# Graph network layers with message passing, hops and edge-scored aggregation

A Trainium2 kernel in raw Bass, and a series of changes to it. Each change is traced through the code, then its result is given.

The kernel runs graph layers over edges that are sorted into `NG` groups of `G = 8` tiles, each of 128 edges. SP and GpSimd move rows by plain, gather and scatter DMAs. The tensor queue multiplies one-hot matrices with gathered rows, the scalar queue moves PSUM results, and the vector queue builds the one-hots, accumulates, and normalises. In the last phase each group passes through `first_layer`, an `h1` layer, an `h2` layer and the `W3t` matmuls into `ps[4]`; the resulting `esc` scales the rows in `gat`, which `segment_edges` then sums. The buffers `h1r`, `h2r`, `esc` and `ps[4]` are single, so counting semaphores between the queues decide when the next group may overwrite them.

## The inputs

The reference program's inputs, by name, type and shape:

~~~text
x: float32 [6250, 64]
src: int32 [206250]
dst: int32 [206250]
edge_attr_8: float32 [206250, 8]
edge_type_16: int32 [206250]
edge_weight: float32 [206250]
L0_gnn_basis_msg_wt: float32 [64, 64, 16]
L0_gnn_basis_msg_bias: float32 [64, 16]
L0_gnn_basis_self_wt: float32 [64, 64, 16]
L0_gnn_basis_self_bias: float32 [64, 16]
L0_gnn_lin_comb: float32 [1, 16]
L1_gnn_weight: float32 [16, 64, 64]
L3_gnn_W_src: float32 [64, 64]
L3_gnn_b_src: float32 [64]
L3_gnn_W_tgt: float32 [64, 64]
L3_gnn_b_tgt: float32 [64]
L3_gnn_W_edge: float32 [64, 8]
L3_gnn_b_edge: float32 [64]
L3_gnn_W1: float32 [64, 192]
L3_gnn_b1: float32 [64]
L3_gnn_W2: float32 [32, 64]
L3_gnn_b2: float32 [32]
L3_gnn_W3: float32 [1, 32]
L3_gnn_b3: float32 [1]
~~~

## The kernel

This version passes the check below. Parts that the changes do not touch are left out, as marked.

~~~python
from contextlib import ExitStack
import concourse.bass as bass
from concourse import mybir
F32 = mybir.dt.float32
I32 = mybir.dt.int32
I16 = mybir.dt.int16
ALU = mybir.AluOpType
ACT = mybir.ActivationFunctionType
AX = mybir.AxisListType
P = 128
LN_EPS = 1e-5
L2_EPS = 1e-12
NEG_SLOPE = 0.01
G = 8
R = 4
def gnn_kernel(nc, x, src, dst, edge_attr, etype, eweight, msg_wt, msg_b, self_wt, self_b, lin, rel_w,
               W_src, b_src, W_tgt, b_tgt, W_edge, b_edge, W1, b1, W2, b2, W3, b3, out):
    N, D = x.shape
    E = src.shape[0]
    EA = edge_attr.shape[1]
    NREL = rel_w.shape[0]
    NBASE = msg_wt.shape[2]
    H2 = W2.shape[0]
    NODE_BLOCKS = -(-N // P)
    BG = 4
    NJ = -(-NODE_BLOCKS // BG)
    NB = NJ * BG
    NP = NB * P
    TILES = -(-E // P)
    assert NJ % 2 == 1 and NJ >= 5
    NC = -(-(TILES + NODE_BLOCKS - 1) // P)
    STEPS = NC * P
    assert STEPS % (G * R) == 0 and D == 64 and G * EA == 64 and H2 == 32
    NG = STEPS // G
    PAD_DST = NODE_BLOCKS * P - 1
    assert PAD_DST >= N
    DA = D + 1
    NH = 3
    assert NC % 2 == 1 and NC >= 5
    assert NB * P + P < 2 ** 15
    LN_SPLIT = 2 * BG
    RW = (4 + EA) * P + 1
    NT = G
    ACC_ROWS = NP + P
    EDGE = 2
    with ExitStack() as ctx:
        def sb(name, shape, dt=F32):
            return ctx.enter_context(nc.sbuf_tensor(name, shape, dt))
        def sem(name):
            return ctx.enter_context(nc.semaphore(name))
        def dram(name, shape, dt=F32):
            return nc.dram_tensor(name, shape, dt).ap()
# ... lines 53 to 62 left out
        X = sb("X", [P, NB * D])
        H = sb("H", [P, NB * DA])
        TMP = sb("TMP", [P, NB * D])
        AG = sb("AG", [P, NB * D])
# ... lines 67 to 81 left out
        S = sb("S", [P, 2, G, P])
        ST = sb("ST", [P, 2, G, P])
# ... lines 84 to 94 left out
        TO = sb("TO", [P, BG * NREL * D])
        HS = sb("HS", [P, 2, BG * DA])
        HT = sb("HT", [DA, 2, BG * P])
# ... lines 98 to 107 left out
        WR = sb("WR", [D, NREL * D])
# ... lines 109 to 145 left out
        ps = [ctx.enter_context(nc.psum_tensor(f"ps{i}", [P, 512], F32)) for i in range(8)]
        SEMS = """src_rows gathers_begun turns_begun zero_ok pool_const const_ok edges_in lin_in w_in w0_ok rel_in mlp_in mlp_const mlp_T mlp_Tc
# ... lines 148 to 162 left out
        FULL = E // STEPS
        REST = E - FULL * STEPS
        NFULL = N // P
        PZ = next(u for u in range(1, 64) if ACC_ROWS % (P * u) == 0 and ACC_ROWS // (P * u) <= G)
        NREST = N - NFULL * P
        TF = E // P
        EREST = (E - TF * P) * EA
        assert 0 < EREST and STEPS - TF - 1 <= P and P * EA <= 2 * G * D
        def wait(eng, semaphore, value):
            if not isinstance(value, int) or value > 0:
                eng.wait_ge(semaphore, value)
        def turns(eng, n, body):
            body(0)
            with eng.Fori(1, n - 1) as i:
                body(i)
            body(n - 1)
        def column_turns(eng, body):
            body(0, 0)
            with eng.Fori(0, (NC - 3) // 2) as i:
                for h in range(2):
                    body(i * 2 + (h + 1), 1 - h)
            body(NC - 2, 1)
            body(NC - 1, 0)
        @block.sync
        def _(sp):
# ... lines 188 to 219 left out
            sp.wait_ge(s_["tiles_ok"], 1)
            sp.dma_start(start_d.rearrange("(p c) -> p c", c=NC), start[:]).then_inc(s_["start_out"], 16)
            sp.dma_start(rec_d.rearrange("(p c) j -> p c j", c=NC)[:, :, RW - 1:RW], q[:].bitcast(I32).rearrange("p (c u) -> p c u", u=1),
                         allow_slow_non_contiguous=True).then_inc(s_["rec_out"], 16)
            sp.wait_ge(s_["start_out"], 16)
            sp.dma_start(startB, start_d.rearrange("(u s) -> u s", u=1).to_broadcast([P, STEPS])).then_inc(s_["start_in"], 16)
            def tables(n, tab, width):
                hb = BG // 2
                def group(j):
                    for h in range(2):
                        sp.wait_ge(s_["proj_mv"], (n * NJ + j) * BG + (h + 1) * hb)
                        if not isinstance(j, int):
                            sp.sem_inc(s_["turns_begun"], 1)
                        sp.dma_start(tab.rearrange("(p b) f -> p b f", p=P)[:, bass.ds(j * BG + h * hb, hb), :],
                                     TO[:, h * hb * width:(h + 1) * hb * width].rearrange("p (b f) -> p b f", f=width)).then_inc(tab_out[h], 16)
                turns(sp, NJ, group)
            tables(0, tab0, D)
            with sp.Fori(0, NC) as c:
# ... lines 238 to 242 left out
                sp.dma_start(attr_s[bass.ds(c * (P // G), P // G), :, :].rearrange("g p m -> p g m"),
                             eo.rearrange("p (g m) -> p g m", m=G * EA)).then_inc(s_["attr_out"], 16)
            sp.wait_ge(s_["stair_out"], 48 * NC)
            sp.wait_ge(s_["attr_out"], 16 * NC)
            sp.dma_start(blkR[:], blk_d.rearrange("(u s) -> u s", u=1)).then_inc(s_["blk_in"], 16)
            for k in range(G):
# ... lines 249 to 260 left out
                def rows(i):
                    for r in range(R):
                        g = i * R + r
                        wait(sp, s_["hop_M"], m * NG + g - R + 1)
                        for t, tab in enumerate((rel_d, src_d)):
                            sp.dma_start(raw[:, r, t, :], tab[bass.ds(g * G, G), :].rearrange("(u k) e -> u (k e)", u=1)
                                         .to_broadcast([P, G * P])).then_inc(rows_in[r], 16)
# ... lines 268 to 278 left out
            def edge_rows(i):
                for r in range(R):
                    g = i * R + r
                    wait(sp, s_["ST_ok"], g - R + 1)
                    sp.dma_start(raw[:, r, 0, :], rel_d[bass.ds(g * G, G), :].rearrange("(u k) e -> u (k e)", u=1)
                                 .to_broadcast([P, G * P])).then_inc(rows_in[r], 16)
                    wait(sp, s_["aT_ps"], g - R + 1)
                    sp.dma_start(attrG[:, r, :], attr_s[bass.ds(g, 1), :, :].rearrange("g p m -> (g p) m")).then_inc(attr_in[r], 16)
# ... lines 287 to 293 left out
        @block.gpsimd
        def _(pool):
            pool.iota(iotaI[:], [[1, P]], base=0, channel_multiplier=0).then_inc(s_["pool_const"], 1)
            pool.iota(iotaPi[:], [[0, 1]], base=0, channel_multiplier=1).then_inc(s_["pool_const"], 1)
            pool.memset(ident[:], 0.0).then_inc(s_["pool_const"], 1)
            pool.memset(lower[:], 1.0).then_inc(s_["pool_const"], 1)
            pool.wait_ge(s_["pool_const"], 4)
            pool.affine_select(out=ident[:], in_=ident[:], compare_op=ALU.not_equal, fill=1.0, base=0,
                               pattern=[[-1, P]], channel_multiplier=1).then_inc(s_["pool_const"], 1)
            pool.affine_select(out=lower[:], in_=lower[:], compare_op=ALU.is_gt, fill=0.0, base=0,
                               pattern=[[1, P]], channel_multiplier=-1).then_inc(s_["pool_const"], 1)
            pool.iota(tile_i[:], [[P, NC]], base=0, channel_multiplier=1).then_inc(s_["pool_const"], 1)
            pool.wait_ge(s_["rec_out"], 16 * 9)
            def records(c, h):
                pool.wait_ge(s_["tcol_ok"], c + 1)
                if not isinstance(c, int):
                    pool.sem_inc(s_["gathers_begun"], 1)
                pool.indirect_dma_start(rec_buf[h][:, 0:RW].bitcast(I32), None, rec_d,
                                        bass.IndirectOffsetOnAxis(ap=tcol[:, h:h + 1], axis=0)).then_inc(stair_g[h], 16)
            column_turns(pool, records)
            def gathers(n, table, width):
                with pool.Fori(0, NG // R) as i:
                    for r in range(R):
                        pool.wait_ge(s_["idx_ok"], i * R + n * NG + r + 1)
                        pool.sem_inc(s_["gathers_begun"], 1)
                        for k in range(G):
                            pool.indirect_dma_start(gat[:, r, k * width:(k + 1) * width], None, table,
                                                    bass.IndirectOffsetOnAxis(ap=idx[:, r, k:k + 1], axis=0)).then_inc(gather_ok[r], 16)
            for h in range(2):
                pool.wait_ge(tab_out[h], 16 * NJ)
            pool.wait_ge(s_["attr_out"], 16 * NC)
            gathers(0, tab0, D)
            for h in range(2):
                pool.wait_ge(tab_out[h], 32 * NJ)
            gathers(1, tab1.rearrange("n (r f) -> (n r) f", f=D), D)
            pool.wait_ge(s_["tabs_zero"], 16 * NH * NT)
            for m in range(NH):
                def scatters(i):
                    for r in range(R):
                        g = i * R + r
                        pool.wait_ge(s_["rows_ok"], m * NG + g + 1)
                        if not isinstance(g, int):
                            pool.sem_inc(s_["gathers_begun"], 1)
                        for k in range(G):
                            if k % (G // 2) == 0:
                                h = k // (G // 2)
                                wait(pool, scat_ok[h], (m * NG + g) * 16 * (G // 2))
                                if not isinstance(g, int):
                                    pool.sem_inc(s_["gathers_begun"], 1)
                            pool.indirect_dma_start(acc_d[m][k], bass.IndirectOffsetOnAxis(ap=idx[:, r, k:k + 1], axis=0),
                                                    gat[:, r, k * D:(k + 1) * D], None, compute_op=ALU.add).then_inc(scat_ok[k // (G // 2)], 16)
                turns(pool, NG // R, scatters)
            for h in range(2):
                pool.wait_ge(tab_out[h], 48 * NJ)
            gathers(EDGE, tab3, 2 * D)
        @block.scalar
        def _(act):
            parts = [0]
            def std(b0, b1):
                parts[0] += 1
                act.wait_ge(s_["ln_var"], parts[0])
                act.activation(s3[:, b0:b1], s2[:, b0:b1], ACT.Sqrt).then_inc(s_["ln_std"], 1)
# ... lines 356 to 359 left out
            act.copy(W2t[:], ps[1][:, 0:2 * H2])
            act.copy(W3t[:], ps[1][0:2 * H2, P:P + 2]).then_inc(s_["mlp_Tc"], 2)
            act.wait_ge(s_["mlp_mm"], 1)
            act.wait_ge(s_["zero_ok"], 2)
# ... lines 364 to 366 left out
            def turn(n, ln_parts):
                def stage(j, q):
                    wait(act, s_["hT_ps"], n * NJ + j - 1)
                    act.copy(HS[:, q, :], H[:, bass.ds(j * (BG * DA), BG * DA)]).then_inc(s_["hs_ok"], 1)
                    act.wait_ge(s_["hT_ps"], n * NJ + j + 1)
                    wait(act, s_["proj_ps"], (n * NJ + j - 1) * BG)
                    act.copy(HT[:, q, :], ps[q][0:DA, :]).then_inc(s_["ht_ok"], 1)
                def move(j):
                    for b in range(BG):
# ... lines 376 to 380 left out
                        if n == 0:
                            act.copy(TO[:, b * D:(b + 1) * D], ps[bank][:, 0:D])
                            ins = act.copy(AG[:, block_cols], ps[bank][:, D:2 * D])
                        elif n == 1:
                            act.copy(TO[:, b * NREL * D:b * NREL * D + 512], ps[bank][:])
                            ins = act.copy(TO[:, b * NREL * D + 512:(b + 1) * NREL * D], ps[bank + 1][:])
                        else:
                            act.copy(TO[:, b * 2 * D:(b + 1) * 2 * D], ps[bank][:, 0:2 * D])
                            act.copy(TMP[:, block_cols], ps[bank][:, 2 * D:3 * D])
                            ins = act.copy(AG[:, block_cols], ps[bank][:, 3 * D:4 * D])
                        ins.then_inc(s_["proj_mv"], 1)
                act.wait_ge(s_["ln_ok"], ln_parts - 1)
                stage(0, 0)
# ... lines 394 to 406 left out
            def attributes(c):
                act.wait_ge(s_["stair_T"], c + 1)
                wait(act, s_["attr_out"], c * 16)
                for hb in range(2):
                    o = eo.rearrange("p (s a) -> p a s", a=EA)[:, 4 * hb:4 * hb + 4, :]
                    ins = act.copy(o, ps[5 + hb][:].rearrange("p (a s) -> p a s", a=4))
                ins.then_inc(s_["stair_e"], 1)
            turns(act, NC, attributes)
            def indices(n, table):
                with act.Fori(0, NG // R) as i:
                    for r in range(R):
                        act.wait_ge(s_["mm_ok"], i * R + n * NG + r + 1)
                        act.copy(idx[:, r, :], table[:, bass.ds(i * (R * G) + r * G, G)]).then_inc(s_["idx_ok"], 1)
# ... lines 420 to 428 left out
                def out_rows(i):
                    for r in range(R):
                        g = i * R + r
                        act.wait_ge(s_["sum_ps"], m * NG + g + 1)
                        for h in range(2):
                            wait(act, scat_ok[h], (m * NG + g - R + 1) * 16 * (G // 2))
                        act.copy(idx[:, r, :], rowT[:, bass.ds(g * G, G)])
                        act.copy(gat[:, r, 0:G * D], ps[2 + r % 2][:]).then_inc(s_["rows_ok"], 1)
# ... lines 437 to 442 left out
            def attr_turn(g, h):
                act.wait_ge(s_["aT_ps"], g + 1)
                act.copy(attrT[:, h, :], ps[5 * h][0:G * EA, 0:P]).then_inc(s_["aT_ok"], 1)
            def edges(i):
                for r in range(R):
                    g = i * R + r
                    if not (isinstance(g, int) and g >= NG - 2):
                        attr_turn(g + 2, r % 2)
                    act.wait_ge(s_["h1_ps"], g + 1)
                    act.activation(h1[:], ps[2][:], ACT.Identity, bias=b1c[:, 0:1]).then_inc(s_["h1_sb"], 1)
                    act.wait_ge(s_["h2_ps"], g + 1)
                    act.activation(h2[:], ps[3][0:2 * H2, :], ACT.Identity, bias=b2c[:, 0:1]).then_inc(s_["h2_sb"], 1)
                    q = (r - 1) % R
                    if isinstance(g, int) and (g == 0 or g - 1 + R >= NG):
                        continue
                    act.wait_ge(s_["mm_ok"], g + (EDGE * NG + R))
                    act.copy(idx[:, q, :], srcT[:, bass.ds((g + (R - 1)) * G, G)]).then_inc(s_["idx_ok"], 1)
# ... lines 460 to 463 left out
        def _(pe):
# ... lines 465 to 476 left out
            pe.matmul(ps[3][:, 0:1], W1t[:, 2 * D:4 * D], be[:], start=True, stop=True)
            pe.matmul(ps[3][0:EA, D:2 * D], Ae[:], W1t[:, 2 * D:3 * D], start=True, stop=True).then_inc(s_["mlp_mm"], 1)
            pe.wait_ge(s_["base_mm"], 1)
            pe.matmul(ps[7][:, 0:1], lower[:], tot[:], start=True, stop=True).then_inc(s_["base_mm"], 1)
            def project(n, w, width, k):
                def turn(j, q):
                    pe.wait_ge(s_["hs_ok"], n * NJ + j + 1)
                    wait(pe, s_["ht_ok"], n * NJ + j - 1)
                    for b in range(BG):
                        ins = pe.transpose(ps[q][0:DA, b * P:(b + 1) * P], HS[:, q, b * DA:(b + 1) * DA], ident[:])
                    ins.then_inc(s_["hT_ps"], 1)
                def products(j, q):
                    pe.wait_ge(s_["ht_ok"], n * NJ + j + 1)
                    for b in range(BG):
                        bank = 2 + 2 * (b % 2)
                        wait(pe, s_["proj_mv"], (n * NJ + j) * BG + b - 1)
                        for w0 in range(0, width, 512):
                            c = min(512, width - w0)
                            ins = pe.matmul(ps[bank + w0 // 512][:, 0:c], HT[0:k, q, b * P:(b + 1) * P], w[0:k, w0:w0 + c],
                                            start=True, stop=True)
                        ins.then_inc(s_["proj_ps"], 1)
                turn(0, 0)
                for j in (0, 1):
# ... lines 500 to 506 left out
            def segment(n):
                def groups(i):
                    for r in range(R):
                        pe.wait_ge(gather_ok[r], i * (16 * G) + (n * (NG // R) + 1) * 16 * G)
                        pe.wait_ge(s_["S_ok"], i * R + n * NG + r + 1)
                        wait(pe, s_["acc_ok"], (i * R + n * NG + r - 1) * G)
                        for k in range(G):
                            ins = pe.matmul(ps[6 + r % 2][:, k * D:(k + 1) * D], S[:, r % 2, k, :], gat[:, r, k * D:(k + 1) * D],
                                            start=True, stop=True)
                        ins.then_inc(s_["mm_ok"], 1)
                turns(pe, NG // R, groups)
            pe.wait_ge(s_["mlp_c"], 3)
# ... lines 519 to 521 left out
            def columns(c, h):
                pe.wait_ge(s_["stair_f"], c + 1)
                for f in range(4):
                    src_ap = fld[:, f * P:(f + 1) * P] if f != 2 else rec_buf[h][:, 2 * P:3 * P]
                    pe.transpose(ps[4][:, f * P:(f + 1) * P], src_ap, ident[:])
                wait(pe, s_["stair_e"], c)
                for a in range(EA):
                    ins = pe.transpose(ps[5 + a // 4][:, (a % 4) * P:(a % 4 + 1) * P],
                                       rec_buf[h][:, 4 * P:(4 + EA) * P].rearrange("p (e a) -> p a e", a=EA)[:, a, :], ident[:])
                ins.then_inc(s_["stair_T"], 1)
            column_turns(pe, columns)
            pe.wait_ge(s_["stair_e"], NC)
            pe.wait_ge(s_["stair_done"], 1)
            segment(0)
# ... lines 536 to 539 left out
            def spread(bank, g, h, attributes):
                pe.reg_load(regs, blkR[0:1, bass.ds(g * G, G)])
                cols = [pe.snap(x_, min_val=0, max_val=(NODE_BLOCKS - 1) * D) for x_ in regs]
                if attributes:
                    pe.matmul(ps[bank][:], attrT[:, h, :], Web[:].rearrange("p k f -> p (k f)"), start=True, stop=True)
                for k in range(G):
                    ins = pe.matmul(ps[bank][:, k * D:(k + 1) * D], ST[:, h, k, :], AG[:, bass.ds(cols[k], D)],
                                    start=not attributes, stop=True, skip_group_check=attributes)
                return ins
            for m in range(NH):
                def spread_next(g, h):
                    pe.wait_ge(s_["hop_ST"], m * NG + g + 1)
                    spread(h, g, h, False).then_inc(s_["msg_ps"], 1)
                def hops(i):
                    for r in range(R):
                        g, h = i * R + r, r % 2
                        if not (isinstance(g, int) and g == NG - 1):
                            spread_next(g + 1, 1 - h)
                        pe.wait_ge(s_["msg_ok"], m * NG + g + 1)
                        wait(pe, s_["rows_ok"], m * NG + g - 1)
                        for k in range(G):
                            ins = pe.matmul(ps[2 + h][:, k * D:(k + 1) * D], S[:, h, k, :], pre[:, h, k * D:(k + 1) * D],
                                            start=True, stop=True)
                        ins.then_inc(s_["sum_ps"], 1)
                spread_next(0, 0)
                turns(pe, NG // R, hops)
            project(2, W4, 4 * D, DA)
            pe.wait_ge(s_["web_in"], 16 * G)
            def attr_turn(g, i, r):
                pe.wait_ge(attr_in[r], (i + 1) * 16)
                if not isinstance(g, int):
                    pe.sem_inc(s_["turns_begun"], 1)
                pe.transpose(ps[5 * (r % 2)][0:G * EA, 0:P], attrG[:, r, :], ident[:]).then_inc(s_["aT_ps"], 1)
            def first_layer(g, h):
                pe.wait_ge(s_["ST_ok"], g + 1)
                pe.wait_ge(s_["aT_ok"], g + 1)
                spread(1, g, h, True).then_inc(s_["pre_ps"], 1)
            def segment_edges(g, r):
                h = r % 2
                pe.wait_ge(s_["ge_ok"], g + 1)
                pe.wait_ge(s_["acc_ok"], (EDGE * NG + g - 1) * G)
                for k in range(G):
                    ins = pe.matmul(ps[6 + h][:, k * D:(k + 1) * D], S[:, h, k, :], gat[:, r, k * 2 * D:k * 2 * D + D],
                                    start=True, stop=True)
                ins.then_inc(s_["mm_ok"], 1)
            def edges(i):
                for r in range(R):
                    g = i * R + r
                    last = isinstance(g, int) and g == NG - 1
                    if not (isinstance(g, int) and g >= NG - 2):
                        attr_turn(g + 2, i if r < R - 2 else i + 1, (r + 2) % R)
                    pe.wait_ge(s_["pre_ok"], g + 1)
                    for k in range(G // 2):
                        ins = pe.transpose(ps[2][:, k * P:(k + 1) * P], pre[:, 0, k * P:(k + 1) * P], ident[:])
                    ins.then_inc(s_["h1_ps"], 1)
                    if not last:
                        first_layer(g + 1, (r + 1) % 2)
                    pe.wait_ge(s_["h1_ok"], g + 1)
                    pe.matmul(ps[3][0:2 * H2, :], W2t[:], h1r[:], start=True, stop=True).then_inc(s_["h2_ps"], 1)
                    if not (isinstance(g, int) and g == 0):
                        segment_edges(g - 1, (r - 1) % R)
                    pe.wait_ge(s_["h2_ok"], g + 1)
                    for k in range(G // 2):
                        ins = pe.matmul(ps[4][:, 2 * k:2 * k + 2], h2r[:, k * P:(k + 1) * P], W3t[:], start=True, stop=True)
                    ins.then_inc(s_["e_ps"], 1)
            attr_turn(0, 0, 0)
            attr_turn(1, 0, 1)
            first_layer(0, 0)
            turns(pe, NG // R, edges)
            segment_edges(NG - 1, R - 1)
        @block.vector
        def _(dve):
            steps = [0]
            def chain(ins):
                steps[0] += 1
                ins.then_inc(s_["dve"], 1)
                dve.wait_ge(s_["dve"], steps[0])
            def wide(a):
                return a[:].rearrange("p (b u) -> p b u", u=1).to_broadcast([P, NB, D])
            dve.memset(X[:], 0.0)
            dve.memset(dstI, PAD_DST)
            dve.memset(srcI, 0)
            dve.memset(wI, 0)
            chain(dve.memset(tyI, 0))
            dve.sem_inc(s_["zero_ok"], 1)
            dve.memset(pre[:], 0.0)
            dve.memset(W2n[:], 0.0)
            dve.memset(W3n[:], 0.0)
            dve.memset(Web[:], 0.0)
            chain(dve.memset(H[:], 1.0))
            dve.sem_inc(s_["zero_ok"], 1)
            dve.wait_ge(s_["pool_const"], 7)
            dve.tensor_copy(iotaN[:], iotaI[:])
            chain(dve.tensor_copy(iotaP[:], iotaPi[:]))
            dve.tensor_scalar(junkP[:], iotaP[:], float(NP), None, ALU.add)
            chain(dve.tensor_copy(stepN[:], tile_i[:]))
            dve.sem_inc(s_["const_ok"], 1)
            parts = [0]
            def layernorm(*bounds):
                for b0, b1 in zip(bounds, bounds[1:]):
# ... lines 640 to 642 left out
                    per_row = t1.rearrange("p (b u) -> p b u", u=1).to_broadcast([P, b1 - b0, D])
                    chain(dve.tensor_reduce(t1, xb, AX.X, ALU.add))
                    chain(dve.tensor_scalar(t1, t1, 1.0 / D, None, ALU.mult))
                    chain(dve.tensor_tensor(hb, xb, per_row, ALU.subtract))
                    chain(dve.tensor_tensor(tb, hb, hb, ALU.mult))
                    chain(dve.tensor_reduce(t2, tb, AX.X, ALU.add))
                    chain(dve.tensor_scalar(t2, t2, 1.0 / D, LN_EPS, ALU.mult, ALU.add))
                    dve.sem_inc(s_["ln_var"], 1)
                    dve.wait_ge(s_["ln_std"], parts[0])
                    chain(dve.reciprocal(t1, t3))
                    chain(dve.scalar_tensor_tensor(hb, hb, 0.0, per_row, ALU.max, ALU.mult))
                    dve.sem_inc(s_["ln_ok"], 1)
            dve.wait_ge(s_["x_in"], 32)
            layernorm(0, LN_SPLIT, NB)
            dve.wait_ge(s_["w_in"], 16 * 5)
            for half, wv in enumerate((srcT, rowT)):
                v = wv[0:DA, 0:D * NBASE].bitcast(F32).rearrange("i (o b) -> i o b", b=NBASE)
                c3 = linB[:].rearrange("i (u b) -> i u b", u=1).to_broadcast([DA, D, NBASE])
                chain(dve.tensor_tensor(v, v, c3, ALU.mult))
                chain(dve.tensor_reduce(W0[:, half * D:(half + 1) * D], v, AX.X, ALU.add))
            dve.sem_inc(s_["w0_ok"], 1)
            dve.wait_ge(s_["edges_in"], 16 * 8)
            hi = TMP[:, 0:STEPS].bitcast(I32)
            dve.tensor_scalar(hi, srcI, 7, None, ALU.logical_shift_right)
            chain(dve.tensor_scalar(srcI, srcI, P - 1, None, ALU.bitwise_and))
            chain(dve.scalar_tensor_tensor(srcI, srcI, float(NB), hi, ALU.mult, ALU.add))
            dve.sem_inc(s_["src_rows"], 1)
            dv = dstI.rearrange("p (c j) -> p c j", j=P)
# ... lines 671 to 673 left out
            chain(dve.tensor_copy(cnt[:], edgeB[:, 1, :]))
            chain(dve.scalar_tensor_tensor(cnt[:], cnt[:], 1.0, blo[:], ALU.add, ALU.subtract))
            chain(dve.tensor_reduce(tot[:], cnt[:], AX.X, ALU.add))
            dve.sem_inc(s_["base_mm"], 1)
            dve.wait_ge(s_["base_mm"], 2)
            chain(dve.tensor_copy(start[:, 0:1], ps[7][:, 0:1]))
            for c in range(1, NC):
                chain(dve.tensor_tensor(start[:, c:c + 1], start[:, c - 1:c], cnt[:, c - 1:c], ALU.add))
            chain(dve.tensor_tensor(q[:], blo[:], start[:], ALU.subtract))
            dve.sem_inc(s_["tiles_ok"], 1)
            dve.wait_ge(s_["start_in"], 16)
            first = [max(0, c * P - (NODE_BLOCKS - 1)) for c in range(NC)]
            wide_c = P + NODE_BLOCKS - 1
            begun = [TMP[:, c * wide_c:c * wide_c + (c + 1) * P - first[c]] for c in range(NC)]
            for c in range(NC):
                last = dve.tensor_scalar(begun[c], startB[:, first[c]:(c + 1) * P], stepN[:, c:c + 1], None, ALU.is_le)
            chain(last)
            for c in range(NC):
                last = dve.tensor_reduce(cnt[:, c:c + 1], begun[c], AX.X, ALU.add)
            chain(last)
            for c in range(NC):
                last = dve.tensor_scalar(tile_i[:, c:c + 1], cnt[:, c:c + 1], float(first[c] - 1), None, ALU.add)
            chain(last)
            def tiles_of(c, h):
                dve.tensor_copy(tcol[:, h:h + 1], tile_i[:, bass.ds(c, 1)]).then_inc(s_["tcol_ok"], 1)
            def columns(c, h):
# ... lines 700 to 712 left out
                dve.scalar_tensor_tensor(fld[:, 3 * P:4 * P], fld[:, 0:P], float(NREL), fld[:, 3 * P:4 * P],
                                         ALU.mult, ALU.add).then_inc(s_["stair_d"], 1)
                dve.wait_ge(s_["stair_d"], c * 3 + 2)
                dve.tensor_scalar(fld16[:, 1, :], fld[:, P:2 * P], nblk[:, 0:1], None, ALU.add)
                dve.tensor_scalar(fld[:, P:2 * P], fld[:, P:2 * P], nblk[:, 0:1], None, ALU.add).then_inc(s_["stair_f"], 1)
                dve.wait_ge(s_["stair_T"], c + 1)
                dve.tensor_copy(srcT[:, bass.ds(c * P, P)], ps[4][:, 0:P])
# ... lines 720 to 726 left out
            def steps_of(t, g, width=P):
                return t[:, bass.ds(g * G, G)].rearrange("p (k u) -> p k u", u=1).to_broadcast([P, G, width])
            def steps_of1(t):
                return t[:].rearrange("p (k u) -> p k u", u=1).to_broadcast([P, G, D])
            nview = iotaN[:].rearrange("p (u n) -> p u n", u=1).to_broadcast([P, G, P])
            def one_hot(n, g, h):
                wait(dve, s_["mm_ok"], n * NG + g + (R - 1))
                dve.tensor_tensor(S[:, h, :, :], steps_of(relT, g), nview, ALU.is_equal).then_inc(s_["S_ok"], 1)
            regs = [dve.alloc_register(f"dve_blk{k}") for k in range(G)]
            def accumulate(n, i, r, acc):
                dve.reg_load(regs, blkR[0:1, bass.ds(i * (R * G) + r * G, G)])
                cols = [dve.snap(x_, min_val=0, max_val=(NODE_BLOCKS - 1) * D) for x_ in regs]
                dve.wait_ge(s_["mm_ok"], i * R + (n * NG + r + R + 1))
                for k in range(G):
                    if isinstance(i, int) and n == 0 and (i * R + r) * G + k < 2:
                        pass
                    else:
                        dve.wait_ge(s_["acc_ok"], i * (R * G) + ((n * NG + r) * G + k - 1))
                    a = (acc, TMP)[k % 2][:, bass.ds(cols[k], D)]
                    dve.tensor_tensor(a, a, ps[6 + r % 2][:, k * D:(k + 1) * D], ALU.add).then_inc(s_["acc_ok"], 1)
            def finish(n, acc):
                dve.wait_ge(s_["acc_ok"], (n + 1) * NG * G)
                chain(dve.tensor_tensor(acc[:], acc[:], TMP[:], ALU.add))
            def message_pass(n, acc):
                chain(dve.memset(TMP[:], 0.0))
                one_hot(n, 0, 0)
                def groups(i):
                    for r in range(R):
                        g = i * R + r
                        if not (isinstance(g, int) and g == NG - 1):
                            one_hot(n, g + 1, (r + 1) % 2)
                        accumulate(n, i, r, acc)
                turns(dve, NG // R, groups)
                finish(n, acc)
            dve.wait_ge(s_["blk_in"], 16)
            message_pass(0, AG)
            chain(dve.tensor_tensor(TMPv, AGv, AGv, ALU.mult))
            chain(dve.tensor_reduce(s2[:], TMPv, AX.X, ALU.add))
            dve.sem_inc(s_["nrm_in"], 1)
            dve.wait_ge(s_["nrm_out"], 1)
            chain(dve.tensor_scalar(s1[:], s3[:], L2_EPS, None, ALU.max))
            chain(dve.reciprocal(s1[:], s1[:]))
            chain(dve.tensor_tensor(AGv, AGv, wide(s1), ALU.mult))
            chain(dve.tensor_tensor(Xv, Xv, AGv, ALU.add))
            layernorm(0, LN_SPLIT, NB)
            message_pass(1, X)
# ... lines 773 to 776 left out
            for m in range(NH):
                dve.sem_inc(s_["hop_go"], 1)
                def spreader(g, i, r):
                    dve.wait_ge(rows_in[r], (m * (NG // R) + i + 1) * 32)
                    dve.tensor_scalar(ST[:, r % 2, :, :].rearrange("p k e -> p (k e)"), raw[:, r, 0, :], iotaP[:, 0:1], None,
                                      ALU.is_equal).then_inc(s_["hop_ST"], 1)
                def same_src(g, r):
                    wait(dve, s_["sum_ps"], m * NG + g - 1)
                    dve.tensor_tensor(S[:, r % 2, :, :], raw[:, r, 1, :].rearrange("p (k e) -> p k e", k=G), steps_of(srcT, g),
                                      ALU.is_equal).then_inc(s_["hop_M"], 1)
                def targets(g, h):
                    dve.wait_ge(s_["hop_M"], g + 1)
                    wait(dve, s_["dup_ok"], g * 4)
                    later = TMP[:, 0:G * P].rearrange("p (k e) -> p k e", k=G)
                    dve.tensor_tensor(later, S[:, h, :, :], mask, ALU.mult).then_inc(s_["dup_ok"], 1)
                    dve.tensor_scalar(away[:], srcT[:, bass.ds(g * G, G)], -1.0, junkP[:, 0:1], ALU.mult, ALU.add)
                    dve.wait_ge(s_["dup_ok"], g * 4 + 1)
                    dve.tensor_reduce(dups[:], later, AX.X, ALU.add).then_inc(s_["dup_ok"], 1)
                    dve.wait_ge(s_["dup_ok"], g * 4 + 2)
                    dve.scalar_tensor_tensor(away[:], dups[:], 0.5, away[:], ALU.is_gt, ALU.mult).then_inc(s_["dup_ok"], 1)
                    dve.wait_ge(s_["dup_ok"], g * 4 + 3)
                    dve.tensor_tensor(rowT[:, bass.ds(g * G, G)], away[:], srcT[:, bass.ds(g * G, G)], ALU.add).then_inc(s_["dup_ok"], 1)
                def weighted(g, r):
                    dve.wait_ge(s_["msg_ps"], m * NG + g + 1)
                    dve.tensor_tensor(pre[:, r % 2, :].rearrange("p (k f) -> p k f", f=D),
                                      ps[r % 2][:].rearrange("p (k f) -> p k f", f=D),
                                      steps_of(wT, g, D), ALU.mult).then_inc(s_["msg_ok"], 1)
                def ahead(g, r):
                    same_src(g, r)
                    if m == 0:
                        targets(g, r % 2)
                    weighted(g, r)
                def groups(i):
                    for r in range(R):
                        g = i * R + r
                        if not (isinstance(g, int) and g == NG - 1):
                            ahead(g + 1, (r + 1) % R)
                        if not (isinstance(g, int) and g >= NG - 2):
                            spreader(g + 2, i if r < R - 2 else i + 1, (r + 2) % R)
                spreader(0, 0, 0)
                ahead(0, 0)
                spreader(1, 0, 1)
                turns(dve, NG // R, groups)
                dve.wait_ge(s_["sum_ps"], (m + 1) * NG)
                dve.sem_inc(s_["hop_go"], 1)
                for t in range(NT):
                    dve.wait_ge(sum_in[t % 2], (m * (NT // 2) + t // 2 + 1) * 16)
                    part = (TMP[:], TO[:, 0:NB * D])[t % 2]
                    if t == 0:
                        chain(dve.tensor_copy(AG[:], part))
                    else:
                        chain(dve.tensor_tensor(AG[:], AG[:], part, ALU.add))
                    dve.sem_inc(s_["sum_mv"], 1)
                chain(dve.tensor_tensor(Hv, Hv, AGv, ALU.add))
            chain(dve.scalar_tensor_tensor(Xv, Hv, 0.25, Xv, ALU.mult, ALU.add))
            layernorm(0, LN_SPLIT, NB)
            def spreader(g, i, r):
                dve.wait_ge(rows_in[r], NH * (NG // R) * 32 + (i + 1) * 16)
                dve.tensor_scalar(ST[:, r % 2, :, :].rearrange("p k e -> p (k e)"), raw[:, r, 0, :], iotaP[:, 0:1], None,
                                  ALU.is_equal).then_inc(s_["ST_ok"], 1)
            def rows_of(r, part):
                return gat[:, r, :].rearrange("p (k f) -> p k f", f=2 * D)[:, :, part * D:(part + 1) * D]
            def first_layer(g, i, r):
                dve.wait_ge(s_["pre_ps"], g + 1)
                dve.wait_ge(gather_ok[r], i * (16 * G) + (EDGE * (NG // R) + 1) * 16 * G)
                dve.tensor_tensor(pre[:, 0, :].rearrange("p (k f) -> p k f", f=D), ps[1][:].rearrange("p (k f) -> p k f", f=D),
                                  rows_of(r, 1), ALU.add).then_inc(s_["pre_ok"], 1)
            def edges(i):
                for r in range(R):
                    g = i * R + r
                    if not (isinstance(g, int) and g < 2):
                        accumulate(EDGE, i if r >= 2 else i - 1, (r + 2) % R, X)
                    dve.wait_ge(s_["h1_sb"], g + 1)
                    dve.scalar_tensor_tensor(h1r[:], h1[:], NEG_SLOPE, h1[:], ALU.mult, ALU.max).then_inc(s_["h1_ok"], 1)
                    one_hot(EDGE, g, r % 2)
                    if not (isinstance(g, int) and g >= NG - 2):
                        spreader(g + 2, i if r < R - 2 else i + 1, (r + 2) % R)
                    dve.wait_ge(s_["h2_sb"], g + 1)
                    dve.scalar_tensor_tensor(h2r[:], h2[:], NEG_SLOPE, h2[:], ALU.mult, ALU.max).then_inc(s_["h2_ok"], 1)
                    if not (isinstance(g, int) and g == NG - 1):
                        first_layer(g + 1, i if r < R - 1 else i + 1, (r + 1) % R)
                    dve.wait_ge(s_["e_ps"], g + 1)
                    dve.tensor_scalar(esc[:], ps[4][:, 0:G], b3c[:, 0:1], 0.0, ALU.add, ALU.max).then_inc(s_["esc_ok"], 1)
                    dve.wait_ge(s_["esc_ok"], g + 1)
                    dve.tensor_tensor(rows_of(r, 0), rows_of(r, 0), steps_of1(esc), ALU.mult).then_inc(s_["ge_ok"], 1)
            spreader(0, 0, 0)
            first_layer(0, 0, 0)
            spreader(1, 0, 1)
            turns(dve, NG // R, edges)
            for r in (R - 2, R - 1):
                accumulate(EDGE, NG // R - 1, r, X)
            finish(EDGE, X)
            dve.sem_inc(s_["pass_ok"], 1)
_INS = ['x', 'src', 'dst', 'edge_attr_8', 'edge_type_16', 'edge_weight', 'L0_gnn_basis_msg_wt', 'L0_gnn_basis_msg_bias',
        'L0_gnn_basis_self_wt', 'L0_gnn_basis_self_bias', 'L0_gnn_lin_comb', 'L1_gnn_weight', 'L3_gnn_W_src', 'L3_gnn_b_src',
        'L3_gnn_W_tgt', 'L3_gnn_b_tgt', 'L3_gnn_W_edge', 'L3_gnn_b_edge', 'L3_gnn_W1', 'L3_gnn_b1', 'L3_gnn_W2', 'L3_gnn_b2',
        'L3_gnn_W3', 'L3_gnn_b3']
def kernel(**inputs):
    import numpy as _np
    import concourse.bacc as _bacc
    from concourse import mybir as _mybir
    from concourse.bass_utils import run_bass_kernel_spmd as _run
    nc = _bacc.Bacc("TRN2", target_bir_lowering=False, num_devices=1)
    arrays, args = {}, []
    for name in _INS:
        a = _np.ascontiguousarray(inputs[name])
        arrays[f"in_{name}_dram"] = a
        args.append(nc.dram_tensor(f"in_{name}_dram", a.shape, _mybir.dt.from_np(a.dtype), kind="ExternalInput").ap())
    o = nc.dram_tensor("out_0_dram", inputs['x'].shape, _mybir.dt.float32, kind="ExternalOutput").ap()
    gnn_kernel(nc, *args, o)
    r = _run(nc, [arrays], core_ids=[0])
    return r.results[0]["out_0_dram"]
~~~

## The check

Each version is built for the chip and then run in the instruction-level simulator with its race detector on. The run must end, and the outputs must be finite and agree with the reference within bounds. A version can fail by a data race (a PSUM bank conflict among them), a semaphore race, a deadlock, NaN or inf, wrong values, a read of memory that it has not written, or a refusal by the build. The simulator fills memory that was never written with NaN and refuses most reads of bytes that still belong to an earlier tile.

## Change 1, to the kernel above

~~~diff
--- before.py
+++ after.py
@@ -574,6 +574,11 @@
                 pe.wait_ge(s_["ST_ok"], g + 1)
                 pe.wait_ge(s_["aT_ok"], g + 1)
                 spread(1, g, h, True).then_inc(s_["pre_ps"], 1)
+            def third_layer(g):
+                pe.wait_ge(s_["h2_ok"], g + 1)
+                for k in range(G // 2):
+                    ins = pe.matmul(ps[4][:, 2 * k:2 * k + 2], h2r[:, k * P:(k + 1) * P], W3t[:], start=True, stop=True)
+                ins.then_inc(s_["e_ps"], 1)
             def segment_edges(g, r):
                 h = r % 2
                 pe.wait_ge(s_["ge_ok"], g + 1)
@@ -592,20 +597,19 @@
                     for k in range(G // 2):
                         ins = pe.transpose(ps[2][:, k * P:(k + 1) * P], pre[:, 0, k * P:(k + 1) * P], ident[:])
                     ins.then_inc(s_["h1_ps"], 1)
+                    if not (isinstance(g, int) and g == 0):
+                        third_layer(g - 1)
                     if not last:
                         first_layer(g + 1, (r + 1) % 2)
                     pe.wait_ge(s_["h1_ok"], g + 1)
                     pe.matmul(ps[3][0:2 * H2, :], W2t[:], h1r[:], start=True, stop=True).then_inc(s_["h2_ps"], 1)
                     if not (isinstance(g, int) and g == 0):
                         segment_edges(g - 1, (r - 1) % R)
-                    pe.wait_ge(s_["h2_ok"], g + 1)
-                    for k in range(G // 2):
-                        ins = pe.matmul(ps[4][:, 2 * k:2 * k + 2], h2r[:, k * P:(k + 1) * P], W3t[:], start=True, stop=True)
-                    ins.then_inc(s_["e_ps"], 1)
             attr_turn(0, 0, 0)
             attr_turn(1, 0, 1)
             first_layer(0, 0)
             turns(pe, NG // R, edges)
+            third_layer(NG - 1)
             segment_edges(NG - 1, R - 1)
         @block.vector
         def _(dve):
@@ -841,6 +845,11 @@
                 dve.wait_ge(gather_ok[r], i * (16 * G) + (EDGE * (NG // R) + 1) * 16 * G)
                 dve.tensor_tensor(pre[:, 0, :].rearrange("p (k f) -> p k f", f=D), ps[1][:].rearrange("p (k f) -> p k f", f=D),
                                   rows_of(r, 1), ALU.add).then_inc(s_["pre_ok"], 1)
+            def scale(g, r):
+                dve.wait_ge(s_["e_ps"], g + 1)
+                dve.tensor_scalar(esc[:], ps[4][:, 0:G], b3c[:, 0:1], 0.0, ALU.add, ALU.max).then_inc(s_["esc_ok"], 1)
+                dve.wait_ge(s_["esc_ok"], g + 1)
+                dve.tensor_tensor(rows_of(r, 0), rows_of(r, 0), steps_of1(esc), ALU.mult).then_inc(s_["ge_ok"], 1)
             def edges(i):
                 for r in range(R):
                     g = i * R + r
@@ -848,6 +857,8 @@
                         accumulate(EDGE, i if r >= 2 else i - 1, (r + 2) % R, X)
                     dve.wait_ge(s_["h1_sb"], g + 1)
                     dve.scalar_tensor_tensor(h1r[:], h1[:], NEG_SLOPE, h1[:], ALU.mult, ALU.max).then_inc(s_["h1_ok"], 1)
+                    if not (isinstance(g, int) and g == 0):
+                        scale(g - 1, (r - 1) % R)
                     one_hot(EDGE, g, r % 2)
                     if not (isinstance(g, int) and g >= NG - 2):
                         spreader(g + 2, i if r < R - 2 else i + 1, (r + 2) % R)
@@ -863,6 +874,7 @@
             first_layer(0, 0, 0)
             spreader(1, 0, 1)
             turns(dve, NG // R, edges)
+            scale(NG - 1, R - 1)
             for r in (R - 2, R - 1):
                 accumulate(EDGE, NG // R - 1, r, X)
             finish(EDGE, X)
~~~

The change moves the tensor queue's last edge layer into `third_layer`, run one group later, and adds `scale` calls for the previous group to the vector queue, whose inline scaling stays. Two things are to be checked: whether each group's `rows_of(r, 0)` is multiplied by its `esc` exactly once, and whether the counts of `esc_ok` and `ge_ok` match what their waits take them to mean.

Group 0's turn on the vector queue still ends with the inline scaling. Its wait for `e_ps` at 1 can be met: `third_layer(0)` runs in the tensor queue's turn for group 1, behind `pre_ok` at 2, and `first_layer(1)` gives that count before the wait. The inline code writes `esc`, multiplies `rows_of(0, 0)` and raises `ge_ok` to 1. In turn 1 `scale(0, 0)` does all of it again, so every group is multiplied twice.

`scale(0, 0)` waits for `e_ps` at 1 and `esc_ok` at 1, both already met. Between the inline multiply, which reads `esc`, and the `tensor_scalar` that overwrites it, the vector queue waits, apart from `e_ps` at 1, only for `h1_sb` at 2. That count follows group 1's transposes, ahead of the tensor queue's wait for `ge_ok` in `segment_edges(0, 0)`, so no count shows that the read has ended. The Trainium skill's page "VectorE: DVE Perf Modes" says the drain between vector operations is no data-visibility fence. The `esc` write races with that read; the second multiply, which ruins the values on a chip too, stands behind it.

Verdict: it fails with a data race.

Result: the version failed with a data race.

~~~text
RaceCondition: Single-core race (core 0)
WRITE(esc) without proper synchronization with prior op READ(esc) which is DVE instruction #7036, but this WRITE is only synchronized with DVE instructions through #7035.
Prior Instruction I-11025 : DVE TensorTensor wait:S[esc_ok]>=1 out=[dt.float32@gat_set:[[4096, 128], [128, 8], [1, 64]]] in=[dt.float32@gat_set:[[4096, 128], [128, 8], [1, 64]], dt.float32@esc_set:[[8, 128], [1, 8], [0, 64]]] op=AluOpType.mult  update:S[ge_ok]++1
[cut]
~~~

## Change 2, to the kernel above

~~~diff
--- before.py
+++ after.py
@@ -574,6 +574,11 @@
                 pe.wait_ge(s_["ST_ok"], g + 1)
                 pe.wait_ge(s_["aT_ok"], g + 1)
                 spread(1, g, h, True).then_inc(s_["pre_ps"], 1)
+            def third_layer(g):
+                pe.wait_ge(s_["h2_ok"], g + 1)
+                for k in range(G // 2):
+                    ins = pe.matmul(ps[4][:, 2 * k:2 * k + 2], h2r[:, k * P:(k + 1) * P], W3t[:], start=True, stop=True)
+                ins.then_inc(s_["e_ps"], 1)
             def segment_edges(g, r):
                 h = r % 2
                 pe.wait_ge(s_["ge_ok"], g + 1)
@@ -592,20 +597,19 @@
                     for k in range(G // 2):
                         ins = pe.transpose(ps[2][:, k * P:(k + 1) * P], pre[:, 0, k * P:(k + 1) * P], ident[:])
                     ins.then_inc(s_["h1_ps"], 1)
+                    if not (isinstance(g, int) and g == 0):
+                        third_layer(g - 1)
                     if not last:
                         first_layer(g + 1, (r + 1) % 2)
                     pe.wait_ge(s_["h1_ok"], g + 1)
                     pe.matmul(ps[3][0:2 * H2, :], W2t[:], h1r[:], start=True, stop=True).then_inc(s_["h2_ps"], 1)
                     if not (isinstance(g, int) and g == 0):
                         segment_edges(g - 1, (r - 1) % R)
-                    pe.wait_ge(s_["h2_ok"], g + 1)
-                    for k in range(G // 2):
-                        ins = pe.matmul(ps[4][:, 2 * k:2 * k + 2], h2r[:, k * P:(k + 1) * P], W3t[:], start=True, stop=True)
-                    ins.then_inc(s_["e_ps"], 1)
             attr_turn(0, 0, 0)
             attr_turn(1, 0, 1)
             first_layer(0, 0)
             turns(pe, NG // R, edges)
+            third_layer(NG - 1)
             segment_edges(NG - 1, R - 1)
         @block.vector
         def _(dve):
@@ -841,6 +845,11 @@
                 dve.wait_ge(gather_ok[r], i * (16 * G) + (EDGE * (NG // R) + 1) * 16 * G)
                 dve.tensor_tensor(pre[:, 0, :].rearrange("p (k f) -> p k f", f=D), ps[1][:].rearrange("p (k f) -> p k f", f=D),
                                   rows_of(r, 1), ALU.add).then_inc(s_["pre_ok"], 1)
+            def scale(g, r):
+                dve.wait_ge(s_["e_ps"], g + 1)
+                dve.tensor_scalar(esc[:], ps[4][:, 0:G], b3c[:, 0:1], 0.0, ALU.add, ALU.max).then_inc(s_["esc_ok"], 1)
+                dve.wait_ge(s_["esc_ok"], g + 1)
+                dve.tensor_tensor(rows_of(r, 0), rows_of(r, 0), steps_of1(esc), ALU.mult).then_inc(s_["ge_ok"], 1)
             def edges(i):
                 for r in range(R):
                     g = i * R + r
@@ -848,6 +857,8 @@
                         accumulate(EDGE, i if r >= 2 else i - 1, (r + 2) % R, X)
                     dve.wait_ge(s_["h1_sb"], g + 1)
                     dve.scalar_tensor_tensor(h1r[:], h1[:], NEG_SLOPE, h1[:], ALU.mult, ALU.max).then_inc(s_["h1_ok"], 1)
+                    if not (isinstance(g, int) and g == 0):
+                        scale(g - 1, (r - 1) % R)
                     one_hot(EDGE, g, r % 2)
                     if not (isinstance(g, int) and g >= NG - 2):
                         spreader(g + 2, i if r < R - 2 else i + 1, (r + 2) % R)
@@ -855,14 +866,11 @@
                     dve.scalar_tensor_tensor(h2r[:], h2[:], NEG_SLOPE, h2[:], ALU.mult, ALU.max).then_inc(s_["h2_ok"], 1)
                     if not (isinstance(g, int) and g == NG - 1):
                         first_layer(g + 1, i if r < R - 1 else i + 1, (r + 1) % R)
-                    dve.wait_ge(s_["e_ps"], g + 1)
-                    dve.tensor_scalar(esc[:], ps[4][:, 0:G], b3c[:, 0:1], 0.0, ALU.add, ALU.max).then_inc(s_["esc_ok"], 1)
-                    dve.wait_ge(s_["esc_ok"], g + 1)
-                    dve.tensor_tensor(rows_of(r, 0), rows_of(r, 0), steps_of1(esc), ALU.mult).then_inc(s_["ge_ok"], 1)
             spreader(0, 0, 0)
             first_layer(0, 0, 0)
             spreader(1, 0, 1)
             turns(dve, NG // R, edges)
+            scale(NG - 1, R - 1)
             for r in (R - 2, R - 1):
                 accumulate(EDGE, NG // R - 1, r, X)
             finish(EDGE, X)
~~~

The change moves the `W3t` matmuls into `third_layer` and the scaling into `scale`, both run one group later, with a final call of each after the turns. Two things are to be checked: whether `h2r` and `ps[4]` are read for one group before the next group overwrites them, and whether the waits on `h2_ok`, `e_ps`, `ge_ok` and `mm_ok` can all be met in the new order.

In turn `g` the vector queue calls `scale(g - 1, (r - 1) % R)` before it writes `h2r`. That call waits for `e_ps` at `g`, raised by the last of `third_layer(g - 1)`'s four matmuls. The Trainium skill's page "TensorE: Matmul & The Clock Gate" says matmuls complete in program order, so all four have read `h2r`. The next writer of `ps[4]`, `third_layer(g)`, waits for `h2_ok` at `g + 1`; the vector queue gives that count after waiting for `esc_ok` at `g`, when its read of `ps[4]` is over. Both buffers are handed on by counts. So is `esc`: `scale` for group `g` waits for `e_ps` at `g + 1`, raised behind the tensor queue's wait for `ge_ok` at `g` in `segment_edges(g - 1, ...)`, and the multiply that reads `esc` for group `g - 1` gives that count.

`third_layer(g - 1)` needs `h2_ok` at `g`, from vector turn `g - 1`, and stands before the wait for `h1_ok`. `segment_edges(g - 1, ...)` needs `ge_ok` at `g`, from `scale` in vector turn `g`. The `mm_ok` waits of that turn need group `g - 2`, summed in tensor turn `g - 1`. The two final calls bring `e_ps` and `ge_ok` to `NG`, releasing `segment_edges(NG - 1, R - 1)` and the last `accumulate`. Each of these waits looks back to work already released.

Verdict: it passes the check.

Result: the version passed the check.

## Change 3, on top of change 2

~~~diff
--- before.py
+++ after.py
@@ -870,7 +870,6 @@
             first_layer(0, 0, 0)
             spreader(1, 0, 1)
             turns(dve, NG // R, edges)
-            scale(NG - 1, R - 1)
             for r in (R - 2, R - 1):
                 accumulate(EDGE, NG // R - 1, r, X)
             finish(EDGE, X)
~~~

The change removes the call `scale(NG - 1, R - 1)` that followed the vector queue's turns over `edges`. Two things are to be checked: whether the last group's `rows_of(r, 0)` in `gat` is multiplied by its `esc` before `segment_edges(NG - 1, R - 1)` reads it, and whether `ge_ok` reaches the value for which that call waits.

Inside `edges` the vector queue calls `scale(g - 1, (r - 1) % R)` for every group except `g == 0`. The first turn therefore makes 3 calls and every later turn 4, covering groups 0 to `NG - 2`. The removed line was the call for group `NG - 1`, so that group's `rows_of(R - 1, 0)` stays unscaled and nothing follows the turns but `accumulate`, `finish` and the increment of `pass_ok`.

Each `scale` raises `ge_ok` once, which gives `NG - 1` counts. On the tensor queue `third_layer(NG - 1)` still runs, and then `segment_edges(NG - 1, R - 1)` executes `pe.wait_ge(s_["ge_ok"], g + 1)`, a wait for `NG`. It stays one short.

The vector queue goes on to `accumulate(EDGE, NG // R - 1, r, X)`. For `r = R - 2` its `mm_ok` count is there, because group `NG - 2` was summed in the last tensor turn. For `r = R - 1` it needs one count more, which comes from the matmuls behind the tensor queue's wait. The vector queue has no `ge_ok` increment left to give, so both queues stop and `pass_ok` is not raised.

Verdict: it deadlocks.

Result: the version deadlocked.

~~~text
DeadlockException: Deadlock detected!
simulate(): machine quiescent with 5 timeline(s) still parked — deadlock:
  The program has branches, so an instruction said to be still to come may never run.
  Core 0: PE is stuck at I-7942 (EventSemaphore, just before kernel.py:587): ge_ok (Sem171) is 207 and must be >= 208. Everything found on this core that adds to it has run; DVE I-12004 (TensorTensor, kernel.py:852) is the last in program order.
  Core 0: DVE is stuck at I-12093 (EventSemaphore, just before kernel.py:750): mm_ok (Sem155) is 627 and must be >= 628. PE I-7950 (Matmult, kernel.py:587) would add 1, but comes 8 instructions after I-7942, where PE is stuck.
[cut]
~~~

## Change 4, to the kernel above

~~~diff
--- before.py
+++ after.py
@@ -574,6 +574,11 @@
                 pe.wait_ge(s_["ST_ok"], g + 1)
                 pe.wait_ge(s_["aT_ok"], g + 1)
                 spread(1, g, h, True).then_inc(s_["pre_ps"], 1)
+            def third_layer(g):
+                pe.wait_ge(s_["h2_ok"], g + 1)
+                for k in range(G // 2):
+                    ins = pe.matmul(ps[4][:, 2 * k:2 * k + 2], h2r[:, k * P:(k + 1) * P], W3t[:], start=True, stop=True)
+                ins.then_inc(s_["e_ps"], 1)
             def segment_edges(g, r):
                 h = r % 2
                 pe.wait_ge(s_["ge_ok"], g + 1)
@@ -592,6 +597,8 @@
                     for k in range(G // 2):
                         ins = pe.transpose(ps[2][:, k * P:(k + 1) * P], pre[:, 0, k * P:(k + 1) * P], ident[:])
                     ins.then_inc(s_["h1_ps"], 1)
+                    if not (isinstance(g, int) and g == 0):
+                        third_layer(g - 1)
                     if not last:
                         first_layer(g + 1, (r + 1) % 2)
                     pe.wait_ge(s_["h1_ok"], g + 1)
~~~

The change defines `third_layer` on the tensor queue and calls it for the previous group after the transposes of each turn but the first, while the inline `W3t` matmuls stay. Two things are to be checked: whether a vector-queue wait for `e_ps` at `g + 1` is met only once group `g`'s scores are in `ps[4]`, and whether `third_layer(g - 1)` reads `h2r` before group `g` overwrites it.

The inline matmuls of group 0 raise `e_ps` to 1, and `third_layer(0)` in group 1's turn raises it to 2, before the inline matmuls of group 1 run. For group 0 the vector queue's wait for 1 is met by the right scores. For group 1 its wait for 2 is met by a repeat of group 0's, which is a fault in the values.

`h2r` for group `g` is written after `h2_sb` at `g + 1`. That count follows the `W2t` matmul of group `g`, which stands behind `third_layer(g - 1)` on the tensor queue, so this read comes before the overwrite.

A conflict over `ps[4]` arises one group earlier. At the end of its turn 0 the vector queue passes `e_ps` at 1 and reads `ps[4]` into `esc`. Apart from `attr_in`, which a row DMA gives, the tensor queue needs only `pre_ok` at 2, given by `first_layer(1)` before that read, and `h2_ok` at 1 to issue `third_layer(0)`. Its first wait on `ge_ok`, in `segment_edges`, comes later. The four writes and the read use one bank on all 128 partitions with nothing between them, and can collide on a chip too.

Verdict: it fails with a data race.

Result: the version failed with a data race.

~~~text
PsumBankConflict: PSUM bank conflict (core 0): DVE READ(ps4) and the earlier PE WRITE(ps4) both use PSUM bank 4, partitions 0-31, and nothing orders them: the earlier instruction is PE instruction #13884 and engine DVE is only synchronized with PE instructions through #13875. Two engines may not access one 2048-byte PSUM bank within the same 32-partition quadrant at the same time, reads included and whether or not their bytes overlap (here partitions 0-127 on PE and 0-127 on DVE): the bank is one single-ported RAM per partition and the hardware does not arbitrate. On trn2 the NEFF runs to completion and NRT reports TRAINIUM_NC_ERROR_TYPE_PSUM_COLLISION (NRT_EXEC_COMPLETED_WITH_ERR, code 1004), a colliding read can return corrupted data and a colliding Activation or DVE write is mostly dropped; measured for every pairing of a PE write, an Activation read or write and a DVE read or write in one block, clean across quadrants and across banks. Order the two with a semaphore wait, or put them on different banks. (neuron-cc's scheduler fences such pairs, in a pass concourse does not run; Tile serializes the accesses to each PSUM bank.)
[cut]
~~~
